# A change to a kernel

A Trainium2 kernel in raw Bass. Each change is traced through the code before it is run; then its result is given, and at the end why.

## The inputs

From the reference program:

~~~python
kernel_name = 'mk_xattn_ffn_d1_seqx_r2_d04c1f'
~~~

The reference program's inputs, by name, type and shape:

~~~text
x: float32 [8, 512, 512]
ctx_1024: float32 [8, 77, 512]
mask_BxSxS2_bk1: bool [8, 512, 77]
L0_xattn_W_merge: float32 [512, 512]
L0_xattn_b_merge: float32 [512]
L0_ffn_sim_matrix: float32 [512, 16]
L0_ffn_gates: float32 [16]
L0_ffn_q_proj: float32 [16, 512, 64]
L0_ffn_k_proj: float32 [16, 512, 64]
L0_ffn_v_proj: float32 [16, 512, 64]
L0_ffn_o_proj: float32 [16, 64, 512]
~~~

## The kernel

This version passes the check below. Parts that the changes do not touch are left out, as marked.

~~~python
from contextlib import ExitStack
import concourse.bass as bass
from concourse import mybir
ALU = mybir.AluOpType
ACT = mybir.ActivationFunctionType
AX = mybir.AxisListType
F32 = mybir.dt.float32
F32R = mybir.dt.float32r
U8 = mybir.dt.uint8
P = 128
NEG_INF = -1.0e9
CAUSAL_FILL = -1.0e30
LN_EPS = 1e-5
NORM_FLOOR = 1e-12
HEAD_SCALE = 0.125
# ... lines 16 to 23 left out
PROJECT_AT = {13: (0, 0), 15: (0, 1), 17: (1, 0), 18: (1, 1), 21: (2, 0), 23: (2, 1), 25: (3, 0), 26: (3, 1)}
STATS_SLOT, NORM_SLOT, H_T_SLOT, LOGITS_SLOT = 0, 1, 3, 4
LOGITS_T_SLOT = 5
class Seq:
    def __init__(self):
        self.base, self.k, self.static = 0, 0, 0
    def step(self):
        self.k += 1
        return self.base + self.k
# ... lines 33 to 40 left out
    def leave(self, per, turns):
        assert self.k == per, (self.k, per)
        self.base = self.static = self.first + per * turns
        self.k = 0
def products(a, b):
    return ((a[0], b[0]), (a[0], b[1]), (a[1], b[0]))
def cross_attention_then_experts_kernel(nc, x, ctx_in, mask, merge_t, bias, sim, gates, w_qkv, w_o, out):
    B, S, D = x.shape
    C = ctx_in.shape[1]
    E = sim.shape[1]
    DH = w_qkv.shape[2] // E // 3
    TILES = S // P
    KC = D // P
    Q3 = 3 * DH
    PAIRS = E // 2
    SLOTS = TILES * PAIRS
    OC = E * DH // P
    HALF = OC // 2
    CP = C + 1
    CE = CP + CP % 2
    assert TILES == 4 and KC == 4 and PAIRS == 8 and DH == 64 and SLOTS == 32 and B == 8
    W_COLS = w_qkv.shape[1] * w_qkv.shape[2]
    W_PIECE = W_COLS // B
    REV_TOP = float(E)
    x2_dram = nc.dram_tensor("x2_scratch", (B, S, D), F32, kind="Internal").ap()
    whole = ExitStack()
    with whole:
# ... lines 68 to 72 left out
            def sem(name):
                return stack.enter_context(nc.semaphore(name))
# ... lines 75 to 77 left out
        sb, _, sem, pair = alloc(whole)
        Wqkv = pair("Wqkv", [P, W_COLS])
        simn = pair("simn", [P, KC, E])
        ident = sb("ident", [P, P])
        ident_r = sb("ident_r", [P, P], F32R)
        causal_r = sb("causal_r", [P, P], F32R)
        rev = sb("rev", [P, E])
        neg_sig = sb("neg_sig", [P, E])
        neg_half = sb("neg_half", [P, TILES])
        const_ready = sem("const_ready")
        first = ExitStack()
        with first:
            sb, ps, sem, pair = alloc(first)
            X = [sb(f"X{p}", [P, TILES, D]) for p in range(2)]
            XR = [sb(f"XR{p}", [P, TILES, D]) for p in range(2)]
            CTX = [sb(f"CTX{p}", [C, D]) for p in range(2)]
            ctx = [pair(f"ctx{p}", [CP, D]) for p in range(2)]
            MASK = [sb(f"MASK{p}", [P, TILES, C], U8) for p in range(2)]
            ctx_centred = sb("ctx_centred", [C, D])
            ctxT = pair("ctxT", [P, KC, CE])
            xT = [pair(f"xT{p}", [P, S]) for p in range(2)]
            scoresT = sb("scoresT", [CE, S])
            keep = sb("keep", [P, TILES, C])
            fill = sb("fill", [P, TILES, C])
            scores = sb("scores", [P, TILES, C])
            E_un = sb("E_un", [P, TILES, C])
            att_f = sb("att_f", [P, TILES, CE])
            att = pair("att", [P, TILES, CE])
            G = pair("G", [CP, D])
            mergeT = pair("mergeT", [P, KC, D])
            stage = sb("stage", [P, W_PIECE])
            sim_f = sb("sim_f", [P, KC, E])
            sim_sq = sb("sim_sq", [P, KC, E])
            sim_ss = sb("sim_ss", [P, E])
            sim_rn = sb("sim_rn", [P, E])
            half_e = sb("half_e", [P, E])
            ones_f = sb("ones_f", [P, P])
            gate_e = sb("gate_e", [P, E])
            bias_f = sb("bias_f", [1, D])
            bias_p = pair("bias_p", [1, D])
            causal_f = sb("causal_f", [P, P])
# ... lines 119 to 122 left out
            ctx_mean = sb("ctx_mean", [C, 2])
            neg_max = sb("neg_max", [P, TILES])
            row_sum = sb("row_sum", [P, TILES])
# ... lines 126 to 128 left out
            psST = ps("psST")
            psS = ps("psS")
            psG = ps("psG")
            psX2 = [ps(f"psX2{p}") for p in range(2)]
            psCT_v = psCT[:, 0:KC * CE].rearrange("p (c k) -> p c k", c=KC)
            psS_v = psS[:, 0:TILES * CE].rearrange("p (t k) -> p t k", t=TILES)
            ld_x = [sem(f"ld_x{p}") for p in range(2)]
            ld_ctx = [sem(f"ld_ctx{p}") for p in range(2)]
            ld_mask = [sem(f"ld_mask{p}") for p in range(2)]
            ld_w = sem("ld_w")
            ld_merge = sem("ld_merge")
            ld_sim = sem("ld_sim")
            ld_gates = sem("ld_gates")
            ld_bias = sem("ld_bias")
            st_x2 = [sem(f"st_x2{p}") for p in range(2)]
            bias_placed = sem("bias_placed")
            pool_init = sem("pool_init")
            dve_init = sem("dve_init")
            act_init = sem("act_init")
            sim_normed = sem("sim_normed")
            sim_summed = sem("sim_summed")
            merge_hi = sem("merge_hi")
            merge_lo = sem("merge_lo")
            w_hi = sem("w_hi")
            w_lo = sem("w_lo")
# ... lines 154 to 159 stand in the diff
            xT_moved = sem("xT_moved")
            xT_hi = sem("xT_hi")
            xT_lo = sem("xT_lo")
            xT_used = sem("xT_used")
            scoresT_out = sem("scoresT_out")
            scores_moved = sem("scores_moved")
            scores_read = sem("scores_read")
            mask_ready = sem("mask_ready")
            var_ready = sem("var_ready")
            scale_ready = sem("scale_ready")
            max_ready = sem("max_ready")
            exp_done = sem("exp_done")
            inv_ready = sem("inv_ready")
            att_scaled = sem("att_scaled")
            att_hi = sem("att_hi")
            att_lo = sem("att_lo")
            G_summed = sem("G_summed")
            G_hi = sem("G_hi")
            G_lo = sem("G_lo")
            resid_kept = sem("resid_kept")
            x2_summed = sem("x2_summed")
# ... lines 181 to 200 stand in the diff
                @block.sync
                def _(sp):
                    def tiles_of(dram, i):
                        return dram[bass.ds(i, 1)].rearrange("b (t p) d -> p (b t) d", p=P)
                    sp.dma_start(CTX[0][:], ctx_in[0]).then_inc(ld_ctx[0], 16)
                    sp.dma_start(X[0][:], tiles_of(x, 0)).then_inc(ld_x[0], 16)
                    sp.dma_start(sim_f[:], sim.rearrange("(c p) e -> p c e", p=P)).then_inc(ld_sim, 16)
                    sp.dma_start(MASK[0][:], tiles_of(mask, 0)).then_inc(ld_mask[0], 16)
                    sp.dma_start(gate_e[:], gates.partition_broadcast(P)).then_inc(ld_gates, 16)
                    sp.dma_start(bias_f[:], bias).then_inc(ld_bias, 16)
                    sp.dma_start(CTX[1][:], ctx_in[1]).then_inc(ld_ctx[1], 16)
                    sp.dma_start(X[1][:], tiles_of(x, 1)).then_inc(ld_x[1], 16)
                    sp.dma_start(MASK[1][:], tiles_of(mask, 1)).then_inc(ld_mask[1], 16)
# ... lines 214 to 246 stand in the diff
                @block.gpsimd
                def _(pool):
                    pool.memset(neg_half[:], -0.5).then_inc(pool_init, 1)
                    pool.memset(half_e[:], -0.5).then_inc(pool_init, 1)
                    pool.memset(ones_f[:], 1.0).then_inc(pool_init, 1)
                    pool.wait_ge(pool_init, 3)
                    pool.affine_select(out=ident[:], in_=ones_f[:], compare_op=ALU.is_equal, fill=0.0, base=0,
                                       pattern=[[-1, P]], channel_multiplier=1).then_inc(pool_init, 1)
                    pool.memset(causal_f[:], 0.0).then_inc(pool_init, 1)
                    pool.wait_ge(pool_init, 5)
                    pool.affine_select(out=causal_f[:], in_=causal_f[:], compare_op=ALU.is_ge, fill=CAUSAL_FILL,
                                       base=0, pattern=[[-1, P]], channel_multiplier=1).then_inc(pool_init, 1)
                    pool.iota(rev[:], pattern=[[-1, E]], base=E, channel_multiplier=0,
                              allow_small_or_imprecise_dtypes=True).then_inc(pool_init, 1)
                    def power(m, p):
                        pool.wait_ge(var_ready, m + 1)
                        pool.tensor_tensor(row_scale[p][:], var_in[:], neg_half[:], ALU.pow).then_inc(scale_ready, 1)
# ... lines 264 to 302 stand in the diff
                            act.wait_ge(xT_used, KC * i + c - 1)
                        act.activation(xT[c % 2][0][:], psXT[c % 2][:], ACT.Copy).then_inc(xT_hi, 1)
                    def split_ahead(m):
                        act.wait_ge(ctxT_moved, m + 1)
                        if from_batch(m, 1):
                            act.wait_ge(xT_used, KC * m)
# ... lines 309 to 315 stand in the diff
                                act.activation(E_un[:, t, :], scores[:, t, :], ACT.Exp, bias=neg_max[:, t:t + 1],
                                               accum_out=row_sum[:, t:t + 1]).then_inc(exp_done, 1)
                        if score:
                            split_x(i, 2)
                        if back:
                            act.wait_ge(inv_ready, i)
                            if from_batch(i, 2):
                                act.wait_ge(att_lo, i - 1)
                                act.wait_ge(G_summed, i - 1)
                            for t in range(TILES):
                                last = act.activation(att_f[:, t, 0:C], E_un[:, t, :], ACT.Copy,
                                                      scale=row_inv[:, t:t + 1])
                            last.then_inc(att_scaled, 1)
                            act.wait_ge(att_scaled, i)
# ... lines 330 to 367 stand in the diff
                    own = Seq()
                    def link(ins):
                        ins.then_inc(dve_own, 1)
# ... lines 371 to 384 stand in the diff
                        dve.drain()
                        for t in range(TILES):
                            last = dve.bn_aggr(mv[:, t, :], stats[:, t, :])
                        link(last)
                        if from_batch(m, 1):
                            dve.wait_ge(scale_ready, m)
                        dve.tensor_scalar(var_in[:], mv[:, :, 1], LN_EPS, float(D), ALU.add, ALU.mult
                                          ).then_inc(var_ready, 1)
                    def split_x(i, c):
                        dve.wait_ge(xT_hi, KC * i + c + 1)
                        lo(xT[c % 2][1][:], psXT[c % 2][:], xT[c % 2][0][:], xT_lo)
                    def split_ahead(m):
                        dve.wait_ge(ctxT_hi, m + 1)
                        lo(ctxT[1][:, :, 0:C], psCT_v[:, :, 0:C], ctxT[0][:, :, 0:C], ctxT_lo)
                        split_x(m, 0)
                        split_x(m, 1)
                    def mask_scores(i, p):
                        dve.wait_ge(scores_moved, i + 1)
                        dve.wait_ge(scale_ready, i + 1)
                        dve.wait_ge(mask_ready, i + 1)
                        if from_batch(i, 1):
                            dve.wait_ge(exp_done, TILES * i)
                        for t in range(TILES):
                            last = dve.scalar_tensor_tensor(
                                out=scores[:, t, :], in0=psS_v[:, t, 0:C], scalar=row_scale[p][:, t:t + 1],
                                in1=keep[:, t, :], op0=ALU.mult, op1=ALU.mult)
                        last.then_inc(scores_read, 1)
# ... lines 412 to 433 stand in the diff
                        if score:
# ... lines 435 to 470 stand in the diff
                        pe.wait_ge(centred, m + 1)
                        if from_batch(m, 1):
                            pe.wait_ge(ctxT_lo, m)
                        for c in range(KC):
                            last = pe.transpose(psCT_v[:, c, 0:C], ctx_centred[:, c * P:(c + 1) * P],
                                                ident[0:C, 0:C])
                        last.then_inc(ctxT_moved, 1)
                    def move_x(m, p, c):
                        if c == 0:
                            pe.wait_ge(ld_x[p], 16 * turns(m, p))
                        if from_batch(m, 1) or c >= 2:
                            pe.wait_ge(xT_lo, KC * m + c - 1)
                        for t in range(TILES):
                            last = pe.transpose(psXT[c % 2][:, t * P:(t + 1) * P], X[p][:, t, c * P:(c + 1) * P],
                                                ident[:])
                        last.then_inc(xT_moved, 1)
                    def sum_scores(i, c):
                        pe.wait_ge(xT_lo, KC * i + c + 1)
                        if c == 0:
# ... lines 490 to 511 stand in the diff
                            pe.wait_ge(att_lo, i)
# ... lines 513 to 520 stand in the diff
                                                     start=(t == 0 and n == 0), stop=(t == TILES - 1 and n == 2))
                            last.then_inc(G_summed, 1)
                        if score:
                            pe.wait_ge(scoresT_out, i + 1)
                            if from_batch(i, 1):
                                pe.wait_ge(scores_read, i)
                            for t in range(TILES):
                                last = pe.transpose(psS_v[:, t, 0:C], scoresT[0:C, t * P:(t + 1) * P],
# ... lines 529 to 554 stand in the diff
def experts_block(nc, whole, alloc, x2_dram, w_o, out, Wqkv, simn, ident, ident_r, causal_r, rev, neg_sig,
                  neg_half, const_ready, sizes):
    B, S, D, E, DH, TILES, KC, Q3, PAIRS, SLOTS, OC, HALF = sizes
    N_TILES = B * TILES
    PW = 2 * Q3
    GK = 32 + E
    sb, ps, sem, pair = alloc(whole)
    Wo = pair("Wo", [P, OC, D])
    X2 = sb("X2", [P, D])
    H = sb("H", [P, D])
    hT = [pair(f"hT{p}", [P, D]) for p in range(2)]
# ... lines 566 to 577 left out
    resid = [sb(f"resid{p}", [P, D]) for p in range(2)]
    RW = [sb(f"RW{p}", [P, E]) for p in range(2)]
    RW_all = sb("RW_all", [P, N_TILES * E])
# ... lines 581 to 589 left out
    logit = sb("logit", [P, E])
    rank = sb("rank", [P, E])
    pick1 = sb("pick1", [P, E])
    picks = sb("picks", [P, E])
    other = sb("other", [P, E])
    active = sb("active", [P, E])
# ... lines 596 to 633 left out
    LOOP = B - 3
    def bodies(eng, body, seqs):
# ... lines 636 to 643 left out
        body(B - 1, True, True, False)
        body(B, False, True, False)
    def job_lists(k, b, qkv, attn, last_prep):
        j, g = divmod(k, PAIRS)
        prepare = qkv and (last_prep or j < TILES - 1)
        return j, g, prepare
# ... lines 650 to 660 left out
    with nc.Block() as block:
        @block.sync
        def _(sp):
            sp.dma_start(X2[:], x2_dram[0, 0:P, :]).then_inc(x2_in, 16)
# ... lines 665 to 668 left out
            def row(dram, b, t):
                return dram.rearrange("b (t p) d -> (b t) p d", p=P)[bass.ds(TILES * b + t, 1)].rearrange(
# ... lines 671 to 674 left out
            def load_resid(b, i):
                if not isinstance(b, int) or TILES * (b - 1) + i >= 2:
                    sp.wait_ge(y_out[i % 2], 16 * (2 * (b - 1) + i // 2))
                sp.dma_start(resid[i % 2][:], row(x2_dram, b - 1, i)).then_inc(res_in[i % 2], 16)
            def body(b, qkv, attn, prep):
                for j in range(TILES):
                    if qkv and (prep or j < TILES - 1):
                        sp.wait_ge(h_ready, TILES * b + j + 1)
                        sp.dma_start(X2[:], row(x2_dram, b, j + 1)).then_inc(x2_in, 16)
# ... lines 684 to 701 left out
        def _(pool):
            def powers(t, p):
                pool.wait_ge(pow_asked, t + 1)
                pool.tensor_tensor(pow_out[p][:], pow_in[:], neg_half[:, 0:2], ALU.pow).then_inc(pow_done, 1)
            def keep_gates(t, p):
                pool.wait_ge(rw_ready, t + 1)
                pool.tensor_copy(RW_all[:, bass.ds(t * E, E)], RW[p][:]).then_inc(rw_kept, 1)
# ... lines 709 to 716 left out
            for sign, base in (None, None), (1, 0), (-1, DH - 1):
                for p in range(2):
                    for row in (0, 32):
                        rows = probs[p][row:row + E, :].rearrange("k (c m) -> k c m", m=P)
# ... lines 721 to 733 left out
            def body(b, qkv, attn, prep):
                for k in range(SLOTS):
                    j, g, prepare = job_lists(k, b, qkv, attn, prep)
# ... lines 737 to 739 left out
                    if not attn and k % WO_EVERY == 0:
                        n = k // WO_EVERY
                        pool.wait_ge(wo_hi, n + 1)
                        pool.tensor_tensor(Wo[1][:, n, :], mixed_f[n % 2][:].rearrange("p a l -> p (a l)"),
                                           Wo[0][:, n, :].bitcast(F32), ALU.subtract).then_inc(wo_lo, 1)
                    if attn and k in GATES_AT:
# ... lines 746 to 752 left out
                        pool.tensor_tensor(twice, rw, inv, ALU.mult).then_inc(gates_divided, 1)
                    if attn and k in MIX_AT:
# ... lines 755 to 757 left out
                        pool.tensor_tensor(mixedT[1][:, pair_of, :], mixed_f[u % 2][:],
                                           mixedT[0][:, pair_of, :].bitcast(F32), ALU.subtract).then_inc(mix_lo, 1)
# ... lines 760 to 763 left out
        def _(act):
            moves = Seq()
            def copy_h(t, p):
                if not isinstance(t, int) or t >= 2:
                    act.wait_ge(qkv_summed, PAIRS * (t - 1))
                act.wait_ge(moved, moves.step())
                act.activation(hT[p][0][:], psT[moves.bank()][:], ACT.Copy).then_inc(moved_hi, 1)
            def gate(t):
                act.wait_ge(gate_in_ready, t + 1)
                act.activation(gate_exp[:], gate_in[:], ACT.Exp).then_inc(gate_exp_ready, 1)
            def copy_logits():
                act.wait_ge(moved, moves.step())
                act.activation(logitT[0:E, :], psT[moves.bank()][0:E, 0:P], ACT.Copy).then_inc(moved_hi, 1)
# ... lines 777 to 780 left out
            def body(b, qkv, attn, prep):
                for k in range(SLOTS):
                    j, g, prepare = job_lists(k, b, qkv, attn, prep)
# ... lines 784 to 791 left out
                    if attn and k in PROBS_T_AT:
# ... lines 793 to 797 left out
                        act.activation(keys_of(probsT[i // 2][0], i),
                                       psT[moves.bank()][:, 0:(i + 1) * P].rearrange("p (s l) -> p s l", l=P),
                                       ACT.Copy).then_inc(moved_hi, 1)
                    i = tile_copies(k, qkv, attn)
                    if i is not None:
# ... lines 803 to 809 left out
                        act.activation(qkT[0][:, :, i * P:(i + 1) * P], src, ACT.Copy).then_inc(moved_hi, 1)
                        act.activation(V[0][:, i, :, :], v_twice(i), ACT.Copy).then_inc(v_hi, 1)
# ... lines 812 to 817 left out
                    if attn and k in MIX_AT:
                        h, u = MIX_AT[k]
                        act.wait_ge(moved_lo, moves.step())
# ... lines 821 to 824 left out
                        act.activation(mixedT[0][:, 2 * u:2 * u + 2, :], mixed_f[u % 2][:], ACT.Copy).then_inc(mix_hi, 1)
                    if prepare and g == LOGITS_SLOT:
                        copy_logits()
                    if attn and k in SCORES_AT:
# ... lines 829 to 832 left out
                        act.activation(probs[i % 2][:, 0:(i + 1) * P], psM[:, 0:(i + 1) * P], ACT.Exp,
                                       bias=neg_mx[i % 2][:, 1:2], scale=HEAD_SCALE,
                                       accum_out=p_sum[i % 2][:]).then_inc(exp_done, 1)
                    if attn and k in VALUES_AT:
                        h = VALUES_AT[k]
                        act.wait_ge(valued, 2 * (b - 1) + h + 1)
                        act.activation(attT[h][:], psM[:, 0:2 * P], ACT.Copy).then_inc(attT_out, 1)
# ... lines 840 to 843 left out
        def _(dve):
            own, moves, his = Seq(), Seq(), Seq()
            def link(ins):
                ins.then_inc(own2, 1)
                dve.wait_ge(own2, own.step())
            def lo(dst, cols, dst_hi, view=None):
                moves.step()
                bank = psT[moves.bank()]
                src = bank[:, cols] if view is None else view(bank)
                dve.wait_ge(moved_hi, his.step())
                dve.tensor_tensor(dst, src, dst_hi.bitcast(F32), ALU.subtract).then_inc(moved_lo, 1)
            def row_stats(t):
                dve.wait_ge(x2_in, 16 * (t + 1))
                dve.bn_stats(stats[:], X2[:])
                dve.drain()
                link(dve.bn_aggr(mv[:], stats[:]))
                link(dve.tensor_scalar(pow_tmp[:, 0:1], mv[:, 1:2], LN_EPS, None, ALU.add))
                link(dve.reciprocal(pow_tmp[:, 1:2], pow_tmp[:, 0:1]))
                link(dve.scalar_tensor_tensor(out=pow_tmp[:, 1:2], in0=mv[:, 1:2], scalar=float(D),
                                              in1=pow_tmp[:, 1:2], op0=ALU.mult, op1=ALU.mult))
                dve.tensor_copy(pow_in[:, 0:1], pow_tmp[:, 0:1])
                dve.tensor_scalar(pow_in[:, 1:2], pow_tmp[:, 1:2], NORM_FLOOR ** 2, None, ALU.max
                                  ).then_inc(pow_asked, 1)
# ... lines 867 to 913 left out
            def body(b, qkv, attn, prep):
                for k in range(SLOTS):
                    j, g, prepare = job_lists(k, b, qkv, attn, prep)
# ... lines 917 to 999 left out
        def _(pe):
# ... lines 1001 to 1028 left out
            def body(b, qkv, attn, prep):
# ... lines 1030 to 1032 left out
                for k in range(SLOTS):
                    j, g, prepare = job_lists(k, b, qkv, attn, prep)
# ... lines 1035 to 1123 left out
                    if attn and k in PROJECT_AT:
                        i, part = PROJECT_AT[k]
# ... lines 1126 to 1138 left out
def kernel(x, ctx_1024, mask_BxSxS2_bk1, L0_xattn_W_merge, L0_xattn_b_merge, L0_ffn_sim_matrix, L0_ffn_gates,
# ... lines 1140 to 1144 left out
    E, D, DH = L0_ffn_q_proj.shape
# ... lines 1146 to 1172 left out
~~~

## The check

Each version is built for the chip and then run in the instruction-level simulator with its race detector on. The run must end, and the outputs must be finite and agree with the reference within bounds. A version can fail by a data race, a semaphore race, a deadlock, NaN or inf, wrong values, a read of memory that it has not written, or a refusal by the build. The simulator fills memory that was never written with NaN and refuses most reads of bytes that still belong to an earlier tile.

## Change 1, to the kernel above

~~~diff
--- before.py
+++ after.py
@@ -154,6 +154,7 @@
             ctx_hi = sem("ctx_hi")
             ctx_lo = sem("ctx_lo")
             centred = sem("centred")
+            ctx_summed = sem("ctx_summed")
             ctxT_moved = sem("ctxT_moved")
             ctxT_hi = sem("ctxT_hi")
             ctxT_lo = sem("ctxT_lo")
@@ -181,20 +182,22 @@
             x2_added = sem("x2_added")
             dve_own = sem("dve_own")
             def steps(eng, step, own=None, per=0):
-                step(0, 0, True, True, False)
-                step(1, 1, True, True, True)
+                step(0, 0, True, True, False, False)
+                step(1, 1, True, True, True, False)
                 with eng.Fori(0, (B - 4) // 2) as n:
                     if own:
                         own.enter(n, per)
                     for p in range(2):
-                        step(2 * n + 2 + p, p, True, True, True)
+                        step(2 * n + 2 + p, p, True, True, True, True)
                     if own:
                         own.leave(per, (B - 4) // 2)
-                step(B - 2, 0, True, True, True)
-                step(B - 1, 1, True, False, True)
-                step(B, 0, False, False, True)
+                step(B - 2, 0, True, True, True, True)
+                step(B - 1, 1, True, False, True, True)
+                step(B, 0, False, False, True, True)
+                step(B + 1, 1, False, False, False, True)
             def turns(i, p):
                 return i // 2 + 1 if isinstance(i, int) else (i - p) // 2 + 1
+            FREE = 2
             def from_batch(i, least):
                 return not isinstance(i, int) or i >= least
             with nc.Block() as block:
@@ -214,33 +217,32 @@
                     sp.dma_start(XR[1][:].rearrange("p t d -> p (t d)"), merge_t).then_inc(ld_merge, 16)
                     sp.wait_ge(act_init, 1)
                     sp.dma_start(G[0][C:CP, :].bitcast(F32), bias_p[0][:].bitcast(F32)).then_inc(bias_placed, 16)
-                    sp.wait_ge(dve_init, 1)
+                    sp.wait_ge(dve_init, 2)
                     sp.dma_start(G[1][C:CP, :].bitcast(F32), bias_p[1][:].bitcast(F32)).then_inc(bias_placed, 16)
                     w_flat = w_qkv.rearrange("p c n -> p (c n)")
-                    def step(i, p, score, ahead, back):
-                        j = i - 1
+                    def step(i, p, score, ahead, back, tail):
                         if score:
                             if from_batch(i, 1):
                                 sp.wait_ge(w_hi, i)
                                 sp.wait_ge(w_lo, i)
                             sp.dma_start(stage[:], w_flat[:, bass.ds(i * W_PIECE, W_PIECE)]).then_inc(ld_w, 16)
+                        if tail:
+                            for h in range(2):
+                                sp.wait_ge(x2_added, FREE + TILES * (i - 2) + 2 * h + 2)
+                                dst = x2_dram.rearrange("b (h t p) d -> (b h) p t d", p=P, h=2)
+                                sp.dma_start(dst[bass.ds(2 * (i - 2) + h, 1)].rearrange("a p t d -> p (a t) d"),
+                                             XR[p][:, 2 * h:2 * h + 2, :]).then_inc(st_x2[p], 16)
                         if ahead and not (isinstance(i, int) and i + 2 >= B):
-                            sp.wait_ge(centred, i + 1)
-                            sp.wait_ge(ctx_lo, i + 1)
-                            sp.dma_start(CTX[p][:], ctx_in[bass.ds(i + 2, 1)].rearrange("b c d -> (b c) d")
-                                         ).then_inc(ld_ctx[p], 16)
                             sp.wait_ge(xT_moved, KC * (i + 1))
                             sp.wait_ge(resid_kept, i + 1)
                             sp.wait_ge(var_ready, i + 1)
                             sp.dma_start(X[p][:], tiles_of(x, i + 2)).then_inc(ld_x[p], 16)
                             sp.wait_ge(mask_ready, i + 1)
                             sp.dma_start(MASK[p][:], tiles_of(mask, i + 2)).then_inc(ld_mask[p], 16)
-                        if back:
-                            for h in range(2):
-                                sp.wait_ge(x2_added, TILES * j + 2 * h + 2)
-                                dst = x2_dram.rearrange("b (h t p) d -> (b h) p t d", p=P, h=2)
-                                sp.dma_start(dst[bass.ds(2 * j + h, 1)].rearrange("a p t d -> p (a t) d"),
-                                             XR[1 - p][:, 2 * h:2 * h + 2, :]).then_inc(st_x2[1 - p], 16)
+                            sp.wait_ge(centred, i + 1)
+                            sp.wait_ge(ctx_lo, i + 1)
+                            sp.dma_start(CTX[p][:], ctx_in[bass.ds(i + 2, 1)].rearrange("b c d -> (b c) d")
+                                         ).then_inc(ld_ctx[p], 16)
                     steps(sp, step)
                     for p in range(2):
                         sp.wait_ge(st_x2[p], 16 * B)
@@ -264,39 +266,32 @@
                     def masks(i, p):
                         pool.tensor_scalar(keep[:], MASK[p][:], -1.0, 1.0, ALU.mult, ALU.add)
                         pool.tensor_scalar(fill[:], MASK[p][:], NEG_INF, None, ALU.mult).then_inc(mask_ready, 1)
-                    def step(i, p, score, ahead, back):
+                    def step(i, p, score, ahead, back, tail):
+                        if score:
+                            pool.wait_ge(ld_mask[p], 16 * turns(i, p))
                         if back:
                             pool.wait_ge(att_hi, i)
                             pool.tensor_tensor(att[1][:], att_f[:], att[0][:].bitcast(F32), ALU.subtract
                                                ).then_inc(att_lo, 1)
                         if score:
-                            pool.wait_ge(ld_mask[p], 16 * turns(i, p))
-                            pool.wait_ge(ctx_hi, i + 1)
-                            if from_batch(i, 1):
-                                pool.wait_ge(max_ready, i)
-                            pool.tensor_tensor(ctx[p][1][0:C, :], CTX[p][:], ctx[p][0][0:C, :].bitcast(F32),
-                                               ALU.subtract).then_inc(ctx_lo, 1)
                             masks(i, p)
-                        if ahead:
-                            power(i + 1, 1 - p)
-                        if score:
                             pool.wait_ge(w_hi, i + 1)
                             dst = bass.ds(i * W_PIECE, W_PIECE)
                             pool.tensor_tensor(Wqkv[1][:, dst], stage[:], Wqkv[0][:, dst].bitcast(F32),
                                                ALU.subtract).then_inc(w_lo, 1)
+                        if ahead:
+                            power(i + 1, 1 - p)
+                        if score:
+                            pool.wait_ge(ctx_hi, i + 1)
+                            pool.tensor_tensor(ctx[p][1][0:C, :], CTX[p][:], ctx[p][0][0:C, :].bitcast(F32),
+                                               ALU.subtract).then_inc(ctx_lo, 1)
+                        if isinstance(i, int) and i == 0:
+                            pool.wait_ge(sim_summed, 2)
+                            pool.tensor_tensor(sim_rn[:], sim_ss[:], half_e[:], ALU.pow).then_inc(sim_normed, 1)
                     power(0, 0)
-                    pool.wait_ge(sim_summed, 2)
-                    pool.tensor_tensor(sim_rn[:], sim_ss[:], half_e[:], ALU.pow).then_inc(sim_normed, 1)
                     steps(pool, step)
                 @block.scalar
                 def _(act):
-                    act.wait_ge(ld_bias, 16)
-                    act.activation(bias_p[0][:], bias_f[:], ACT.Copy).then_inc(act_init, 1)
-                    act.wait_ge(ld_gates, 16)
-                    act.activation(gate_e[:], gate_e[:], ACT.Exp, scale=-1.0).then_inc(act_init, 1)
-                    act.wait_ge(pool_init, 6)
-                    act.activation(ident_r[:], ident[:], ACT.Copy).then_inc(const_ready, 1)
-                    act.activation(causal_r[:], causal_f[:], ACT.Copy).then_inc(const_ready, 1)
                     def split_x(i, c):
                         act.wait_ge(xT_moved, KC * i + c + 1)
                         if from_batch(i, 1) or c >= 2:
@@ -309,7 +304,16 @@
                         act.activation(ctxT[0][:, :, 0:C], psCT_v[:, :, 0:C], ACT.Copy).then_inc(ctxT_hi, 1)
                         split_x(m, 0)
                         split_x(m, 1)
-                    def step(i, p, score, ahead, back):
+                    def centre(m, p):
+                        act.wait_ge(ld_ctx[p], 16 * turns(m, p))
+                        if from_batch(m, 1):
+                            act.wait_ge(ctxT_moved, m)
+                        act.activation(ctx_centred[:], CTX[p][:], ACT.Copy, scale=-1.0 / D, accum_out=ctx_mean[:, 0:1]
+                                       ).then_inc(ctx_summed, 1)
+                        act.wait_ge(ctx_summed, m + 1)
+                        act.activation(ctx_centred[:], CTX[p][:], ACT.Identity, bias=ctx_mean[:, 0:1]
+                                       ).then_inc(centred, 1)
+                    def step(i, p, score, ahead, back, tail):
                         if back:
                             act.wait_ge(max_ready, i)
                             for t in range(TILES):
@@ -330,38 +334,50 @@
                             act.activation(att[0][:], att_f[:], ACT.Copy).then_inc(att_hi, 1)
                         if score:
                             split_x(i, 3)
-                            act.wait_ge(ld_ctx[p], 16 * turns(i, p))
-                            if from_batch(i, 2):
-                                act.wait_ge(x2_summed, TILES * (i - 1))
-                            else:
-                                act.wait_ge(dve_init, 2)
-                            act.activation(ctx[p][0][0:C, :], CTX[p][:], ACT.Copy).then_inc(ctx_hi, 1)
+                        if ahead:
+                            centre(i + 1, 1 - p)
+                        if score:
                             act.wait_ge(xT_used, KC * (i + 1))
                             if from_batch(i, 1):
                                 act.wait_ge(scores_moved, i)
                             act.activation(scoresT[:], psST[0:CE, :], ACT.Copy).then_inc(scoresT_out, 1)
+                            act.wait_ge(ld_w, 16 * (i + 1))
+                            dst = bass.ds(i * W_PIECE, W_PIECE)
+                            act.activation(Wqkv[0][:, dst], stage[:], ACT.Copy).then_inc(w_hi, 1)
+                        if back:
+                            act.wait_ge(G_summed, i)
+                            if from_batch(i, 2):
+                                act.wait_ge(x2_summed, TILES * (i - 1))
+                            act.activation(G[0][0:C, :], psG[0:C, :], ACT.Copy).then_inc(G_hi, 1)
+                        if score:
+                            if from_batch(i, 2):
+                                act.wait_ge(x2_summed, TILES * (i - 1))
+                            else:
+                                act.wait_ge(dve_init, 1)
+                            act.activation(ctx[p][0][0:C, :], CTX[p][:], ACT.Copy).then_inc(ctx_hi, 1)
+                        if isinstance(i, int) and i == 0:
+                            act.wait_ge(ld_merge, 16)
+                            act.activation(mergeT[0][:], XR[1][:], ACT.Copy).then_inc(merge_hi, 1)
+                        if ahead:
+                            split_ahead(i + 1)
+                        if score:
                             if from_batch(i, 2):
                                 act.wait_ge(st_x2[p], 32 * (turns(i, p) - 1))
                             elif i == 1:
                                 act.wait_ge(merge_lo, 1)
                             act.activation(XR[p][:], X[p][:], ACT.Copy).then_inc(resid_kept, 1)
-                        if back:
-                            act.wait_ge(G_summed, i)
-                            if from_batch(i, 2):
-                                act.wait_ge(x2_summed, TILES * (i - 1))
-                            act.activation(G[0][0:C, :], psG[0:C, :], ACT.Copy).then_inc(G_hi, 1)
-                        if isinstance(i, int) and i == 0:
-                            act.wait_ge(ld_merge, 16)
-                            act.activation(mergeT[0][:], XR[1][:], ACT.Copy).then_inc(merge_hi, 1)
+                        if isinstance(i, int) and i == 1:
                             act.wait_ge(sim_normed, 2)
                             act.activation(simn[0][:], sim_f[:], ACT.Copy).then_inc(sim_normed, 1)
-                        if ahead:
-                            split_ahead(i + 1)
-                        if score:
-                            act.wait_ge(ld_w, 16 * (i + 1))
-                            dst = bass.ds(i * W_PIECE, W_PIECE)
-                            act.activation(Wqkv[0][:, dst], stage[:], ACT.Copy).then_inc(w_hi, 1)
+                    centre(0, 0)
                     split_ahead(0)
+                    act.wait_ge(ld_bias, 16)
+                    act.activation(bias_p[0][:], bias_f[:], ACT.Copy).then_inc(act_init, 1)
+                    act.wait_ge(ld_gates, 16)
+                    act.activation(gate_e[:], gate_e[:], ACT.Exp, scale=-1.0).then_inc(act_init, 1)
+                    act.wait_ge(pool_init, 6)
+                    act.activation(ident_r[:], ident[:], ACT.Copy).then_inc(const_ready, 1)
+                    act.activation(causal_r[:], causal_f[:], ACT.Copy).then_inc(const_ready, 1)
                     steps(act, step)
                 @block.vector
                 def _(dve):
@@ -371,14 +387,7 @@
                         dve.wait_ge(dve_own, own.step())
                     def lo(dst, src, hi, signal):
                         dve.tensor_tensor(dst, src, hi.bitcast(F32), ALU.subtract).then_inc(signal, 1)
-                    def prepare(m, p):
-                        dve.wait_ge(ld_ctx[p], 16 * turns(m, p))
-                        link(dve.tensor_reduce(ctx_mean[:, 0:1], CTX[p][:], AX.X, ALU.add))
-                        link(dve.tensor_scalar(ctx_mean[:, 1:2], ctx_mean[:, 0:1], -1.0 / D, None, ALU.mult))
-                        if from_batch(m, 1):
-                            dve.wait_ge(ctxT_moved, m)
-                        dve.tensor_scalar(ctx_centred[:], CTX[p][:], ctx_mean[:, 1:2], None, ALU.add
-                                          ).then_inc(centred, 1)
+                    def row_stats(m, p):
                         dve.wait_ge(ld_x[p], 16 * turns(m, p))
                         for t in range(TILES):
                             dve.bn_stats(stats[:, t, :], X[p][:, t, :])
@@ -412,22 +421,36 @@
                         dve.wait_ge(scores_read, i + 1)
                         link(dve.tensor_tensor(scores[:], scores[:], fill[:], ALU.add))
                         dve.tensor_reduce(neg_max[:], scores[:], AX.X, ALU.max, negate=True).then_inc(max_ready, 1)
-                    def step(i, p, score, ahead, back):
-                        q = 1 - p
-                        j = i - 1
+                    def add_residual(i, p, t):
+                        dve.wait_ge(x2_summed, TILES * (i - 2) + t + 1)
+                        dve.wait_ge(resid_kept, i - 1)
+                        dve.tensor_tensor(XR[p][:, t, :], psX2[t % 2][:], XR[p][:, t, :], ALU.add
+                                          ).then_inc(x2_added, 1)
+                    def step(i, p, score, ahead, back, tail):
                         if back:
                             dve.wait_ge(exp_done, TILES * i)
                             dve.reciprocal(row_inv[:], row_sum[:]).then_inc(inv_ready, 1)
                         if score:
                             split_x(i, 2)
+                        if tail:
+                            add_residual(i, p, 0)
+                        if score:
                             split_x(i, 3)
+                        if tail:
+                            for t in range(1, 3):
+                                add_residual(i, p, t)
                         if isinstance(i, int) and i == 0:
+                            dve.wait_ge(ld_sim, 16)
+                            dve.tensor_tensor(sim_sq[:], sim_f[:], sim_f[:], ALU.mult).then_inc(dve_init, 1)
+                            dve.wait_ge(sim_summed, 1)
+                            dve.tensor_scalar(sim_ss[:], psG[:, 0:E], NORM_FLOOR ** 2, None, ALU.max
+                                              ).then_inc(sim_summed, 1)
                             dve.wait_ge(merge_hi, 1)
                             lo(mergeT[1][:], XR[1][:], mergeT[0][:], merge_lo)
-                            dve.wait_ge(sim_normed, 3)
-                            lo(simn[1][:], sim_f[:], simn[0][:], const_ready)
                         if ahead:
-                            prepare(i + 1, q)
+                            row_stats(i + 1, 1 - p)
+                        if tail:
+                            add_residual(i, p, 3)
                         if back:
                             dve.wait_ge(G_hi, i)
                             lo(G[1][0:C, :], psG[0:C, :], G[0][0:C, :], G_lo)
@@ -435,36 +458,28 @@
                             mask_scores(i, p)
                         if ahead:
                             split_ahead(i + 1)
-                        if back:
-                            dve.wait_ge(resid_kept, i)
-                            for t in range(TILES):
-                                dve.wait_ge(x2_summed, TILES * j + t + 1)
-                                dve.tensor_tensor(XR[q][:, t, :], psX2[t % 2][:], XR[q][:, t, :], ALU.add
-                                                  ).then_inc(x2_added, 1)
-                    dve.wait_ge(act_init, 1)
-                    lo(bias_p[1][:], bias_f[:], bias_p[0][:], dve_init)
+                        if isinstance(i, int) and i == 1:
+                            link(dve.tensor_scalar(gate_e[:], gate_e[:], 1.0, None, ALU.add))
+                            link(dve.reciprocal(gate_e[:], gate_e[:]))
+                            dve.tensor_scalar(neg_sig[:], gate_e[:], -1.0, None, ALU.mult).then_inc(const_ready, 1)
+                            dve.wait_ge(sim_normed, 1)
+                            for c in range(KC):
+                                last = dve.tensor_tensor(sim_f[:, c, :], sim_f[:, c, :], sim_rn[:], ALU.mult)
+                            last.then_inc(sim_normed, 1)
+                            dve.wait_ge(sim_normed, 3)
+                            lo(simn[1][:], sim_f[:], simn[0][:], const_ready)
+                    for part in range(2):
+                        dve.memset(ctxT[part][:].bitcast(F32), 0.0)
                     for p in range(2):
                         dve.memset(ctx[p][0][:].bitcast(F32), 1.0)
                         dve.memset(ctx[p][1][:].bitcast(F32), 0.0)
-                    dve.memset(att_f[:], 0.0)
-                    for part in range(2):
-                        last = dve.memset(ctxT[part][:].bitcast(F32), 0.0)
-                    last.then_inc(dve_init, 1)
-                    prepare(0, 0)
+                    dve.memset(att_f[:], 0.0).then_inc(dve_init, 1)
+                    dve.memset(row_sum[:], 1.0).then_inc(x2_added, FREE)
+                    split_ahead(0)
+                    row_stats(0, 0)
                     dve.wait_ge(act_init, 2)
-                    link(dve.tensor_scalar(gate_e[:], gate_e[:], 1.0, None, ALU.add))
-                    link(dve.reciprocal(gate_e[:], gate_e[:]))
-                    dve.tensor_scalar(neg_sig[:], gate_e[:], -1.0, None, ALU.mult).then_inc(const_ready, 1)
-                    dve.wait_ge(ld_sim, 16)
-                    dve.tensor_tensor(sim_sq[:], sim_f[:], sim_f[:], ALU.mult).then_inc(dve_init, 1)
-                    dve.wait_ge(sim_summed, 1)
-                    dve.tensor_scalar(sim_ss[:], psST[:, 0:E], NORM_FLOOR ** 2, None, ALU.max).then_inc(sim_summed, 1)
-                    dve.wait_ge(sim_normed, 1)
-                    for c in range(KC):
-                        last = dve.tensor_tensor(sim_f[:, c, :], sim_f[:, c, :], sim_rn[:], ALU.mult)
-                    last.then_inc(sim_normed, 1)
-                    split_ahead(0)
-                    steps(dve, step, own, 2 * 4)
+                    lo(bias_p[1][:], bias_f[:], bias_p[0][:], dve_init)
+                    steps(dve, step, own, 2 * 2)
                 @block.tensor
                 def _(pe):
                     def move_ctx(m):
@@ -490,22 +505,43 @@
                             pe.wait_ge(ctxT_lo, i + 1)
                             if from_batch(i, 1):
                                 pe.wait_ge(scoresT_out, i)
-                            else:
-                                pe.wait_ge(sim_summed, 2)
                         for n, (a, b) in enumerate(products(ctxT, xT[c % 2])):
                             last = pe.matmul(psST[0:CE, :], a[:, c, :], b[:],
                                              start=(c == 0 and n == 0), stop=(c == KC - 1 and n == 2))
                         last.then_inc(xT_used, 1)
-                    def step(i, p, score, ahead, back):
-                        q = 1 - p
-                        j = i - 1
+                    def sum_x2(i, p, t):
+                        if t == 0:
+                            pe.wait_ge(G_lo, i - 1)
+                            pe.wait_ge(ctx_lo, i - 1)
+                        pe.wait_ge(x2_added, FREE + TILES * (i - 2) + t - 1)
+                        for k, (a, b) in enumerate(products(ctx[p], G)):
+                            last = pe.matmul(psX2[t % 2][:], a[:, t * P:(t + 1) * P], b[:], start=(k == 0), stop=(k == 2))
+                        last.then_inc(x2_summed, 1)
+                    def step(i, p, score, ahead, back, tail):
                         if score:
                             sum_scores(i, 0)
                             move_x(i, p, 2)
+                        if tail:
+                            sum_x2(i, p, 0)
+                        if score:
                             sum_scores(i, 1)
                             move_x(i, p, 3)
+                        if tail:
+                            sum_x2(i, p, 1)
+                        if score:
                             sum_scores(i, 2)
+                        if tail:
+                            sum_x2(i, p, 2)
+                        if score:
                             sum_scores(i, 3)
+                        if tail:
+                            sum_x2(i, p, 3)
+                        if isinstance(i, int) and i == 0:
+                            pe.wait_ge(dve_init, 3)
+                            for c in range(KC):
+                                last = pe.matmul(psG[:, 0:E], ones_f[:], sim_sq[:, c, :], start=(c == 0),
+                                                 stop=(c == KC - 1))
+                            last.then_inc(sim_summed, 1)
                         if ahead:
                             move_ctx(i + 1)
                         if back:
@@ -513,8 +549,9 @@
                             if isinstance(i, int) and i == 1:
                                 pe.wait_ge(merge_lo, 1)
                                 pe.wait_ge(bias_placed, 32)
+                                pe.wait_ge(sim_summed, 2)
                             else:
-                                pe.wait_ge(G_lo, j)
+                                pe.wait_ge(G_lo, i - 1)
                             for t in range(TILES):
                                 for n, (a, b) in enumerate(products(att, mergeT)):
                                     last = pe.matmul(psG[0:CE, :], a[:, t, :], b[:, t, :],
@@ -529,26 +566,12 @@
                                                     ident[0:C, 0:C])
                             last.then_inc(scores_moved, 1)
                         if ahead:
-                            move_x(i + 1, q, 0)
-                            move_x(i + 1, q, 1)
-                        if back:
-                            pe.wait_ge(G_lo, i)
-                            pe.wait_ge(ctx_lo, i)
-                            for t in range(TILES):
-                                if from_batch(j, 1) or t >= 2:
-                                    pe.wait_ge(x2_added, TILES * j + t - 1)
-                                for k, (a, b) in enumerate(products(ctx[q], G)):
-                                    last = pe.matmul(psX2[t % 2][:], a[:, t * P:(t + 1) * P], b[:],
-                                                     start=(k == 0), stop=(k == 2))
-                                last.then_inc(x2_summed, 1)
+                            move_x(i + 1, 1 - p, 0)
+                            move_x(i + 1, 1 - p, 1)
                     pe.wait_ge(pool_init, 4)
                     move_ctx(0)
                     move_x(0, 0, 0)
                     move_x(0, 0, 1)
-                    pe.wait_ge(dve_init, 3)
-                    for c in range(KC):
-                        last = pe.matmul(psST[:, 0:E], ones_f[:], sim_sq[:, c, :], start=(c == 0), stop=(c == KC - 1))
-                    last.then_inc(sim_summed, 1)
                     steps(pe, step)
         experts_block(nc, whole, alloc, x2_dram, w_o, out, Wqkv, simn, ident, ident_r, causal_r, rev, neg_sig,
                       neg_half, const_ready, (B, S, D, E, DH, TILES, KC, Q3, PAIRS, SLOTS, OC, HALF))
~~~

### Trace

**Step 1. The hunks in order.**
- 154: adds semaphore `ctx_summed`.
- 181: `steps` gains a `tail` flag and a step at `B + 1`; `FREE = 2`.
- 214 (sync): waits `dve_init` at 2; x2 stores move to `tail`, using `XR[p]` and offset `FREE`; the `CTX[p]` load moves last.
- 264 (Pool): `ld_mask` is waited first; the `max_ready` wait goes; order of `masks`, `w_lo`, `power`, `ctx_lo` changes; `sim_rn` moves to the end of step 0.
- 264 to 330 (Activation): the prelude moves after `split_ahead(0)`; new `centre` writes `ctx_centred` and `ctx_mean`; `ctx_hi`, `resid_kept`, `w_hi` and `simn[0]` move.
- 371 to 435 (Vector): `prepare` shrinks to `row_stats`; `add_residual` serves batch i-2; sim work spreads over steps 0 and 1; memsets are reordered; `row_sum` memset adds `FREE` to `x2_added`; per-trip links become 2*2.
- 490 to 529 (PE): `sum_x2` serves batch i-2 among the score sums; sim sums move from `psST` to `psG`.

**Step 2. Do the steps cover all batches?** The loop has (8-4)//2 = 2 trips, so i runs 0, 1, 2 to 5, 6, 7, 8, 9. `tail` is true from 2 to 9, which is batches 0 to 7. Parity p of i equals that of i-2, so `XR[p]` and `ctx[p]` name the right batch. Coverage is complete.

**Step 3. Do the `x2_added` counts fit?** After the memset the value is 2. `sum_x2` waits `FREE + TILES * (i - 2) + t - 1`. At i=2: 1, 2, 3, 4, so t=2 needs one add, the one that read `psX2[0]`. At i=5, t=0 the value is 13, which is 11 adds: batch 2's t=2 has been read from `psX2[0]`. At i=9, t=3 it is 32, or 30 adds, covering the add of t=1. The store waits 2+4(i-2)+2h+2: at i=9, h=1 that is 34, all 32 adds. All increments are Vector's, in one queue. The increment of 2 on a compute instruction is a small question: the Trainium skill's overview gives compute semaphores increments of 1; whether the builder refuses 2 is not shown.

**Step 4. Are `ctx`, `G` and `XR` overwritten early?** At step i, `ctx[p][0]` and `G[0]` are written after `act.wait_ge(x2_summed, TILES * (i - 1))`, which includes batch i-2. For i=2 that is 4, batch 0. `sum_x2` waits `G_lo` and `ctx_lo` at i-1, so batch i-2 is complete. `XR[p]` waits `st_x2[p]` at `32 * (turns(i, p) - 1)`; at i=2 that is 32, both halves of batch 0, and at i=6 it is 96, three stores of two halves. `add_residual` waits `resid_kept` at i-1. These hold.

**Step 5. Pool lost `max_ready`; can `masks` overwrite `keep` and `fill` while Vector reads them?** For i from 1 to 7 `back` is true, and `pool.wait_ge(att_hi, i)` precedes `masks`. Activation's `att_hi` number i follows `act.wait_ge(max_ready, i)`. That orders it.

**Step 6. `psG` for the sim sums.** PE writes `psG[:, 0:E]` in step 0 after `dve_init` 3 (att_f 1, bias 2, sim_sq 3). Vector reads it and raises `sim_summed` to 2. PE's step 1 `back` has `pe.wait_ge(sim_summed, 2)`. Later batches wait `G_lo`. `psST` lost its sim user and keeps `scoresT_out`.

**Step 7. Is there a deadlock at the start or in step 1?** In step 0 Vector waits `sim_summed` 1 after `split_x(0, 3)`; PE reaches it after the four score sums, which need only `xT_lo` 4. `merge_hi` needs Activation past `xT_used` 4, `ld_w` 16 and `dve_init` 1, all reachable. In step 1 Vector raises `sim_normed` to 2 after `split_ahead(2)`; Activation's wait at 2 is after its own `split_ahead(2)` and raises 3. Vector's wait at 3 then opens. Links per body are one in `row_stats` and one in `mask_scores`, matching 2*2. No cycle appears.

**Step 8. Is `centre` legal and ordered within itself?** The first ACTIVATE writes -x/D and its accumulator gives -mean; `act.wait_ge(ctx_summed, m + 1)` separates the second write and the bias read. For m≥1 `ctxT_moved` m protects `ctx_centred`. Vector's DRAIN is not involved here.

**Step 9. Who ordered the `ctxT` memset before Activation's first write of it?** Vector still runs `dve.memset(ctxT[part][:].bitcast(F32), 0.0)` for both parts, over all CE columns. Activation writes `ctxT[0][:, :, 0:C]` in `split_ahead(0)`. Before this change Vector did the memsets, then `prepare(0, 0)` raised `centred`; PE's `move_ctx(0)` waited on it and raised `ctxT_moved`, so Activation's wait implied the memset was done. Now `centred` comes from Activation's `centre(0, 0)`.

Waits up to that write: Activation waits `ld_ctx[0]` 16 and `ctx_summed` 1, then `act.wait_ge(ctxT_moved, m + 1)`, with `xT_used` skipped at m=0. PE waits `pool_init` 4 and `centred` 1; `ctxT_lo` is skipped at m=0. The sources are the DMA, Pool, PE and Activation itself. Vector is not among them. `dve_init` is first waited by Activation in step 0, after `split_ahead(0)`.

So the memset of `ctxT[0]` and Activation's copy into the same columns of it are unordered. The memset being first in Vector's queue makes it early in time, but the skill's architecture page says engines run in parallel and synchronise only through semaphores.

**Step 10. Other moved initialisations.** `ctx[p][0]` has `act.wait_ge(dve_init, 1)`, raised by the `att_f` memset behind the `ctx` memsets. `att_f` is written after `inv_ready`, and `row_sum` after `max_ready`, both from Vector. `ctxT[0]` is left open.

**Step 11. Forecast.** The unordered pair of writes on `ctxT[0]` exists on every run of the prelude, before any step begins, and a race detector should name it first. Numbers would probably be right in simulated time, since the memset starts at once while the copy waits on a DMA. The increment of 2 and the Copy accumulator are lesser risks. A data race is expected.

Verdict before the run: it fails with a data race (chance of passing: 9 in 100).

### Result

The version failed with a data race.

~~~text
RaceCondition: Single-core race (core 0)
WRITE(ctxT_hi) without proper synchronization with prior op WRITE(ctxT_hi) which is DVE instruction #1, but this WRITE is only synchronized with DVE instructions through #0.
Prior Instruction I-710 : DVE Memset out=[dt.float32@ctxT_hi_set:[[312, 128], [1, 312]]] mode=Const constant=0 
Current Instruction I-354 : ACT Activation wait:S[ctxT_moved]>=1 out=[dt.float32r@ctxT_hi_set:[[312, 128], [78, 4], [1, 77]]] in=[dt.float32@psCT_set:[[512, 128], [78, 4], [1, 77]], 0, 1, 0] func=ActivationFunctionType.Copy  update:S[ctxT_hi]++1
~~~

## Trying a fix

Step 9 found this fault. The message's prior write, DVE instruction #1 (I-710), is the Memset of `ctxT_hi_set`; the current one, I-354, is the ACT copy that waits `ctxT_moved` 1, ordered only through DVE #0. Activation needs a Vector signal behind that memset; `dve_init` 1 gives it.

~~~diff
--- before.py
+++ after.py
@@ -371,4 +371,5 @@
                             act.activation(simn[0][:], sim_f[:], ACT.Copy).then_inc(sim_normed, 1)
                     centre(0, 0)
+                    act.wait_ge(dve_init, 1)
                     split_ahead(0)
                     act.wait_ge(ld_bias, 16)
~~~

`dve_init` 1 is raised by the `att_f` memset, behind all `ctxT` and `ctx` memsets in Vector's queue, which wait for nothing, so no cycle arises. No count moves: the second increment follows `act_init` 2, hence follows the new wait. Other first writes of memset buffers are ordered through `dve_init` or `max_ready`. What remains is a fault hidden so far in the reordered steps or a left-out line; passing is likely. Chance of passing: 85 in 100.

The patched version passed the check.

The pass confirms the cause: the wait puts Vector's `ctxT` memsets ahead of Activation's first copy, and so cures the fault; the patched version was not run on a chip. That copy now also waits for the `ctx` and `att_f` memsets. The wait on `dve_init` at 1 in Activation's steps 0 and 1 is now redundant but harmless. No other printed place needs mending.

## Why change 1 failed

Engines are ordered only through semaphores; the rule is the Trainium skill's architecture page's. Before the change, Vector's own increment of `centred` in `prepare(0, 0)`, behind the memsets, reached Activation through PE.

On a chip a late memset would zero `ctxT[0]`; the copy waits for a DMA and a transpose, so the memset likely lands first (not run).

The trace in hindsight. Step 9 decided it: it listed every wait ahead of the copy and found Vector in none. The recounts in steps 2 to 6 hold.

Step 7 is false in one clause: the four score sums "need only `xT_lo` 4". `sum_scores(0, 0)` also waits `ctxT_lo` 1; Vector raises that in its own `split_ahead(0)`, before the wait on `sim_summed` 1, so no cycle follows.

Two doubts are settled for this build and simulator, since the patched version keeps both and passes: the increment of `FREE` on `x2_added` (step 3) and the accumulator on the Copy in `centre` (step 11). Step 9's remark that the memset is "early in time", and step 11's that it "starts at once", are timing that no run shows.

To carry over. When the producer of a semaphore moves to another engine, list what the old engine had finished before that increment, such as initial memsets, and check that each later read or write of those bytes by another engine is still ordered behind that work by some chain of waits.
